# A change to a kernel

A Trainium2 kernel in Tile for eight cores. Each change is traced through the code before it is run; then its result is given, and at the end why.

## The inputs

From the reference program:

~~~python
kernel_name = 'mk_cond_seq_d1_seqx_r2_dfc1d5'
~~~

The reference program's inputs, by name, type and shape, before any split over the cores:

~~~text
x: bfloat16 [64, 128, 1024]
cond_2048: bfloat16 [64, 1024]
L0_cond_W_ada: bfloat16 [2048, 1024]
L0_cond_b_ada: bfloat16 [2048]
L0_cond_Wq: bfloat16 [1024, 1024]
L0_cond_Wkd: bfloat16 [256, 1024]
L0_cond_Wku: bfloat16 [256, 256]
L0_cond_Wvu: bfloat16 [256, 256]
L0_cond_Wo: bfloat16 [1024, 1024]
~~~

## The kernel

This version passes the check below.

~~~python
import numpy as np
import ml_dtypes
import concourse.bass as bass
from concourse import mybir
from concourse.libnrt import PhysicalAddress, get_dma_mask_from_physical, logical_to_physical_core_id
BF = mybir.dt.bfloat16
F32 = mybir.dt.float32
ACT = mybir.ActivationFunctionType
ALU = mybir.AluOpType
AX = mybir.AxisListType.X
GROUPS = [list(range(8))]
NB = 8
U = 2
EPS = 1e-05
def input_shard_spec():
    c8 = ("core_a", "core_b", "hbm")
    return {
        "x": (c8, None, None),
        "L0_cond_W_ada": (c8, None),
        "L0_cond_b_ada": (c8,),
        "L0_cond_Wq": (None, c8),
        "L0_cond_Wo": (c8, None),
    }
def _tables():
    bf = ml_dtypes.bfloat16
    freqs = 1.0 / np.float32(10000.0) ** (np.arange(0, 64, 2, dtype=np.float32) / np.float32(64))
    ang = np.arange(128, dtype=np.float32)[None, :] * freqs[:, None]
    cos = np.tile(np.cos(ang), (4, 1)).astype(bf)
    sin = np.tile(np.sin(ang), (4, 1)).astype(bf)
    neg = np.zeros((128, 4, 128), np.float32)
    for p in range(128):
        if p % 32 < 4:
            neg[p, p % 32, :] = -1.0
    return np.concatenate(
        [np.eye(128, dtype=np.float32).astype(bf), cos, sin, neg.reshape(128, 512).astype(bf)], axis=1
    )
def route(lg, node4):
    me = logical_to_physical_core_id(lg, node4, trn_type="TRN2")
    to = logical_to_physical_core_id(lg - lg % 8, node4, trn_type="TRN2")
    pa = PhysicalAddress.from_phys(to)
    return get_dma_mask_from_physical(me, to), pa.pnc, pa.rid
def kernel(tc, ins, outs):
    nc = tc.nc
    x, cond = ins["x"], ins["cond_2048"]
    w_ada, b_ada = ins["L0_cond_W_ada"], ins["L0_cond_b_ada"]
    wq, wkd = ins["L0_cond_Wq"], ins["L0_cond_Wkd"]
    wku, wvu, wo = ins["L0_cond_Wku"], ins["L0_cond_Wvu"], ins["L0_cond_Wo"]
    out = outs[0]
    tab_d = nc.inline_tensor(_tables())
    with (
        tc.sbuf_pool(name="const", bufs=1) as cp,
        tc.sbuf_pool(name="work", bufs=2) as wp,
        tc.tile_pool(name="psQ", bufs=2, space=bass.MemoryType.PSUM) as psQ,
        tc.tile_pool(name="psO", bufs=2, space=bass.MemoryType.PSUM) as psO,
        tc.tile_pool(name="dram", bufs=1, space=bass.MemoryType.DRAM) as dp,
    ):
        sp_cm = tc.sbuf_pool(name="stage", bufs=1)
        sp = sp_cm.__enter__()
        rank0 = nc.sync.partition_id() == 0
        def qmm(shape, dt=F32):
            return psQ.tile(shape, dt, name="q", tag="q")
        def omm(shape, dt=F32):
            return psO.tile(shape, dt, name="o", tag="o")
        psP_cm = tc.tile_pool(name="psP", bufs=4, space=bass.MemoryType.PSUM)
        psP = psP_cm.__enter__()
        def pmm(shape, dt=F32):
            return psP.tile(shape, dt, name="pp", tag="pp")
        def smm(shape, dt=F32):
            return psS.tile(shape, dt, name="S", tag="S")
        tab = cp.tile([128, 896], BF, name="tab")
        ident_t = cp.tile([128, 128], BF, name="ident")
        ident = ident_t[:]
        negsel = tab[:, 256:768].rearrange("p (j s) -> p j s", j=4)
        ones = cp.tile([128, 64], BF, name="ones")
        epst = cp.tile([128, 1], F32, name="epst")
        cond_s = sp.tile([128, 512], BF, name="cond_s")
        ada_s = sp.tile([128, 2, 1024], BF, name="ada_s")
        b_s = sp.tile([1, 256], BF, name="b_s")
        wq_s = sp.tile([128, 8, 128], BF, name="wq_s")
        wq_mine = [sp.tile([128, n], BF, name=f"wq_mine{i}") for i, n in enumerate((256, 256, 512))]
        wkd_s = sp.tile([128, 2, 1024], BF, name="wkd_s")
        wku_s = sp.tile([128, 2, 256], BF, name="wku_s")
        wvu_s = sp.tile([128, 2, 256], BF, name="wvu_s")
        wo_s = sp.tile([128, 1024], BF, name="wo_s")
        xs = [cp.tile([128, 1024], BF, name=f"x{b}") for b in range(NB)]
        zw = cp.tile([128, 128], BF, name="zw")
        nc.vector.memset(zw[:], 0.0)
        nc.scalar.dma_start(out=ident, in_=tab_d[:, 0:128])
        nc.sync.dma_start(out=cond_s[:], in_=cond[:, :].rearrange("b (h k) -> (b h) k", h=2))
        nc.sync.dma_start(out=ada_s[:, 0], in_=w_ada[0:128, :])
        nc.scalar.dma_start(out=ada_s[:, 1], in_=w_ada[128:256, :])
        nc.scalar.preload_act_table_set("natural_log_exp_and_others")
        nc.sync.dma_start(out=b_s[:], in_=b_ada[:].rearrange("(o k) -> o k", o=1))
        for g in range(4):
            nc.sync.dma_start(
                out=wq_s[32 * g : 32 * g + 32], in_=wq[256 * g : 256 * g + 256, :].rearrange("(b i) k -> i b k", b=8)
            )
        nc.sync.dma_start(out=xs[0][:], in_=x[0, :, :])
        nc.sync.dma_start(out=xs[1][:], in_=x[1, :, :])
        nc.sync.dma_start(out=wkd_s[:, 0], in_=wkd[0:128, :])
        nc.gpsimd.memset(ones[:], 1.0)
        nc.gpsimd.memset(epst[:], EPS)
        mtz = []
        for i in range(2):
            z = cp.tile([128, 128], BF, name=f"mtz{i}")
            nc.gpsimd.memset(z[:], 0.0)
            mtz.append(z)
        man = tc.manual_schedule(engines={mybir.EngineType.PE, mybir.EngineType.DVE, mybir.EngineType.Activation})
        man.__enter__()
        def tp8(dst, src):
            for kc in range(8):
                nc.tensor.transpose(dst[:, kc * 128 : kc * 128 + 128], src[:, kc * 128 : kc * 128 + 128], ident)
        condT = sp.tile([128, 8, 64], BF, name="condT")
        adaT = [sp.tile([128, 8, 128], BF, name=f"adaT{r}") for r in range(2)]
        warm_ps = pmm([128, 512])
        def warm(n):
            for i in range(n):
                nc.tensor.matmul(warm_ps[:, 0:128], lhsT=zw[:], rhs=zw[:], start=True, stop=True)
        warm(24)
        t = pmm([128, 1024], BF)
        for kk in range(4):
            nc.tensor.transpose(t[:, kk * 128 : kk * 128 + 128], cond_s[:, kk * 128 : kk * 128 + 128], ident)
        nc.vector.tensor_copy(
            condT[:].rearrange("p (h k) b -> p k b h", h=2), t[:, 0:512].rearrange("p (k b h) -> p k b h", k=4, h=2)
        )
        pr = pmm([128, 512])
        for r in range(2):
            for hh in range(2):
                t = (pmm if r == 0 else omm)([128, 1024], BF)
                for kk in range(4):
                    kc = hh * 4 + kk
                    nc.tensor.transpose(t[:, kk * 128 : kk * 128 + 128], ada_s[:, r, kc * 128 : kc * 128 + 128], ident)
                dst = adaT[r][:, hh * 4 : hh * 4 + 4, :]
                tv = t[:, 0:512].rearrange("p (k o) -> p k o", k=4)
                if hh == 0:
                    nc.scalar.copy(dst, tv)
                else:
                    nc.vector.tensor_copy(dst, tv)
        for r in range(2):
            o = pr[:, r * 64 : r * 64 + 64]
            for kc in range(8):
                nc.tensor.matmul(o, lhsT=adaT[r][:, kc, :], rhs=condT[:, kc, :], start=(kc == 0), stop=False)
            mm = nc.tensor.matmul(o, lhsT=b_s[:, r * 128 : r * 128 + 128], rhs=ones[0:1, 0:64], start=False, stop=True)
        pdone = mm
        wqt = [pmm([128, 1024], BF), qmm([128, 1024], BF)]
        for blk in range(8):
            nc.tensor.transpose(wqt[blk // 4][:, blk % 4 * 128 : blk % 4 * 128 + 128], wq_s[:, blk, :], ident)
        for i in range(2):
            nc.scalar.copy(wq_mine[i][:], wqt[0][:, i * 256 : i * 256 + 256])
        xhs, hTs, Q, B, lnt = {}, {}, {}, {}, {}
        def bn_half(b, s, end=True):
            if s == 0:
                st = wp.tile([128, 2, 6], F32, name="st", bufs=3)
                mv = wp.tile([128, 2], F32, name="mv", bufs=3)
                rs = wp.tile([128, 1], F32, name="rs", bufs=3)
                lnt[b] = mv, rs, st
            mv, rs, st = lnt[b]
            nc.vector.bn_stats(st[:, s, :], xs[b][:, s * 512 : s * 512 + 512])
            return bn_end(b) if s == 1 and end else None
        def bn_end(b):
            mv, rs, st = lnt[b]
            return nc.vector.bn_aggr(mv[:], st[:])
        def bn(b):
            bn_half(b, 0)
            return bn_half(b, 1)
        def rstd(b):
            mv, rs, _ = lnt[b]
            nc.scalar.activation(rs[:], mv[:, 1:2], ACT.Ln, bias=epst[:])
            nc.scalar.activation(rs[:], rs[:], ACT.Exp, scale=-0.5)
        def xhat(b):
            mv, rs, _ = lnt.pop(b)
            xh = xhs[b] = wp.tile([128, 1024], BF, name="xh", bufs=3)
            nc.vector.tensor_scalar(xh[:], xs[b][:], mv[:, 0:1], rs[:], op0=ALU.subtract, op1=ALU.mult)
        proj = cp.tile([128, 8, 2, 8], F32, name="proj")
        mod = cp.tile([128, 8, 2, 8], F32, name="mod")
        pcopy = nc.vector.tensor_copy(proj[:].rearrange("p s r b -> p r s b"), pr[:, 0:128].rearrange("p (r s b) -> p r s b", r=2, s=8))
        bn_half(0, 0)
        nc.vector.tensor_copy(wq_mine[2][:], wqt[1][:, 0:512])
        gate = bn_half(0, 1)
        modw = mod[:].rearrange("p s r b -> p s (r b)")
        wqT = [cp.tile([128, 8, n, 128], BF, name=f"wqT{i}") for i, n in enumerate((2, 2, 4))]
        wqd = [w[:].rearrange("p r c m -> p r (c m)") for w in wqT]
        with tc.collective(replica_groups=GROUPS, shared_outs=[modw] + wqd, sems=4) as cc:
            inc = cc.remote_dma_broadcast_einops(
                modw, proj[:].rearrange("p s r b -> p s (r b)"), remote_sem=cc.sems[0], rearrange="R P S F -> S P R F"
            )
            incs = [
                cc.remote_dma_broadcast_einops(wqd[h], wq_mine[h][:], remote_sem=cc.sems[1 + h], repeat="R p f -> S p R f")
                for h in range(3)
            ]
            cc.wait_inc(cc.sems[0], inc, acquire=[modw])
            for h in range(3):
                cc.wait_inc(cc.sems[1 + h], incs[h], acquire=[wqd[h]])
        def late_load(out, in_, after):
            ld = nc.sync.dma_start(out=out, in_=in_)
            tc.add_manual_dep(
                ld.ins, after.ins.name,
                mybir.DependencyInfo(mybir.DependencyClass.Sync, mybir.DependencyReason.DATA), reason="exchange first",
            )
        late_load(wkd_s[:, 1], wkd[128:256, :], pdone)
        warm(8)
        rstd(0)
        late_load(wku_s[:], wku[:, :].rearrange("(r p) k -> p r k", p=128), gate)
        late_load(wvu_s[:], wvu[:, :].rearrange("(r p) k -> p r k", p=128), gate)
        late_load(tab[:, 0:768], tab_d[:, 128:896], gate)
        late_load(xs[2][:], x[2, :, :], gate)
        late_load(wo_s[:], wo[:, :], gate)
        for b in range(3, NB):
            late_load(xs[b][:], x[b, :, :], gate)
        wkdT = cp.tile([128, 8, 256], BF, name="wkdT")
        wkuT = cp.tile([128, 2, 2, 4, 32], BF, name="wkuT")
        wvuT = cp.tile([128, 2, 256], BF, name="wvuT")
        woT = cp.tile([128, 8, 8, 128], BF, name="woT")
        modf = mod[:].rearrange("p R r b -> p (R r) b")
        modA = cp.tile([128, 8, 8], F32, name="modA")
        modB = modf[:, 8:16, :]
        def wkd_prep(r):
            t = pmm([128, 1024], BF)[:]
            tp8(t, wkd_s[:, r, :])
            tv = t.rearrange("p (k o) -> p k o", k=8)
            nc.scalar.copy(wkdT[:, :, r * 128 : r * 128 + 128], tv)
        def wkv_prep():
            t = pmm([128, 1024], BF)[:]
            for r in range(2):
                for c in range(2):
                    lo = (c * 2 + r) * 128
                    nc.tensor.transpose(t[:, lo : lo + 128], wku_s[:, r, c * 128 : c * 128 + 128], ident)
                    nc.tensor.transpose(t[:, 512 + lo : 640 + lo], wvu_s[:, r, c * 128 : c * 128 + 128], ident)
            for c in range(2):
                nc.vector.tensor_copy(
                    wkuT[:, c].rearrange("p f g i -> p g f i"),
                    t[:, c * 256 : c * 256 + 256].rearrange("p (g f i) -> p g f i", g=4, f=2),
                )
            nc.vector.tensor_copy(wvuT[:], t[:, 512:1024].rearrange("p (c o) -> p c o", c=2))
        wo_mine = sp.tile([128, 8, 128], BF, name="wo_mine")
        wop = sp.tile([128, 8, 4, 32], BF, name="wop")
        def wo_perm():
            wv = wo_s[:].rearrange("p (g j f i) -> p f j g i", g=4, j=4, f=2)
            for f in range(2):
                nc.gpsimd.tensor_copy(wop[:, f * 4 : f * 4 + 4], wv[:, f])
        def wo_gather():
            t = omm([128, 1024], BF)
            tp8(t, wop[:].rearrange("p c g i -> p (c g i)"))
            nc.scalar.copy(wo_mine[:], t[:].rearrange("p (c n) -> p c n", c=8))
            dst = woT[:].rearrange("p r c n -> p r (c n)")
            with tc.collective(replica_groups=GROUPS, shared_outs=[dst], sems=1) as cc:
                inc = cc.remote_dma_broadcast_einops(
                    dst, wo_mine[:].rearrange("p c n -> p (c n)"), remote_sem=cc.sems[0], repeat="R p f -> S p R f"
                )
                cc.wait_inc(cc.sems[0], inc, acquire=[dst])
        def tr_pe1(b, mk):
            hTs[b] = wp.tile([128, 8, 128], BF, name="hT")
            t = mk([128, 1024], BF)
            tp8(t, xhs[b][:])
            return t
        def tr_mod1(b, t):
            for kc in range(8):
                nc.scalar.activation(
                    hTs[b][:, kc, :], t[:, kc * 128 : kc * 128 + 128], ACT.Identity,
                    scale=modA[:, kc, b : b + 1], bias=modB[:, kc, b : b + 1],
                )
        def tr(b, mk=qmm):
            tr_mod1(b, tr_pe1(b, mk))
        def tr_pe(b, mk, cut=4):
            hTs[b] = wp.tile([128, 8, 128], BF, name="hT")
            ts = [mk([128, 1024], BF), mk([128, 1024], BF)]
            for kc in range(8):
                i, k = (0, kc) if kc < cut else (1, kc - cut)
                nc.tensor.transpose(ts[i][:, k * 128 : k * 128 + 128], xhs[b][:, kc * 128 : kc * 128 + 128], ident)
            return ts
        def tr_mod(b, ts, cut=4):
            for kc in range(8):
                i, k = (0, kc) if kc < cut else (1, kc - cut)
                src, dst = ts[i][:, k * 128 : k * 128 + 128], hTs[b][:, kc, :]
                if i == 0:
                    nc.vector.tensor_scalar(dst, src, modA[:, kc, b : b + 1], modB[:, kc, b : b + 1], op0=ALU.mult, op1=ALU.add)
                else:
                    nc.scalar.activation(dst, src, ACT.Identity, scale=modA[:, kc, b : b + 1], bias=modB[:, kc, b : b + 1])
        def q_mm(b, h, jj):
            alloc(b)
            if jj == 0:
                qps[b, h] = qmm([128, 512])
            w = wqT[jj] if h == 0 else wqT[2][:, :, 2 * jj : 2 * jj + 2]
            for f in range(2):
                c0 = (f * 2 + jj) * 128
                for kc in range(8):
                    nc.tensor.matmul(
                        qps[b, h][:, c0 : c0 + 128], lhsT=w[:, kc, f, :], rhs=hTs[b][:, kc, :], start=(kc == 0), stop=(kc == 7)
                    )
            if jj == 1:
                nc.scalar.copy(Q[b]["q"][:, :, 2 * h : 2 * h + 2, :], qps.pop((b, h))[:].rearrange("p (f j t) -> p f j t", f=2, j=2))
        qps = {}
        def q_j(b, h):
            q_mm(b, h, 0), q_mm(b, h, 1)
        def kd(b):
            alloc(b)
            ps = qmm([128, 512])
            for r in range(2):
                for kc in range(8):
                    nc.tensor.matmul(
                        ps[:, r * 128 : r * 128 + 128], lhsT=wkdT[:, kc, r * 128 : r * 128 + 128],
                        rhs=hTs[b][:, kc, :], start=(kc == 0), stop=(kc == 7),
                    )
            nc.scalar.copy(Q[b]["ckv"][:], ps[:, 0:256].rearrange("p (r t) -> p r t", r=2))
        def alloc(b):
            if b in Q:
                return
            Q[b] = dict(
                q=wp.tile([128, 2, 5, 128], BF, name="q_s", bufs=3),
                ckv=wp.tile([128, 2, 128], BF, name="ckv"),
                v=wp.tile([128, 256], BF, name="v_s", bufs=3),
                c=wp.tile([128, 2, 5, 128], BF, name="cq", bufs=3),
                s=wp.tile([128, 2, 5, 128], BF, name="sq", bufs=3),
                r=wp.tile([128, 2, 5, 128], BF, name="qr", bufs=3),
            )
        def kv(b):
            ckv = Q[b]["ckv"]
            ps = qmm([128, 512])
            for f in range(2):
                for c in range(2):
                    nc.tensor.matmul(
                        ps[:, f * 128 : f * 128 + 128], lhsT=wkuT[:, c, f].rearrange("p g i -> p (g i)"),
                        rhs=ckv[:, c, :], start=(c == 0), stop=(c == 1),
                    )
            for c in range(2):
                nc.tensor.matmul(ps[:, 256:512], lhsT=ckv[:, c, :], rhs=wvuT[:, c, :], start=(c == 0), stop=(c == 1))
            nc.scalar.copy(Q[b]["q"][:, :, 4, :], ps[:, 0:256].rearrange("p (f t) -> p f t", f=2))
            nc.scalar.copy(Q[b]["v"][:], ps[:, 256:512])
        def rope(b, lo, hi):
            q, c, s_, r = (Q[b][k][:, :, lo:hi] for k in "qcsr")
            cosb = tab[:, 0:128].unsqueeze(1).unsqueeze(1).to_broadcast([128, 2, hi - lo, 128])
            sinb = tab[:, 128:256].unsqueeze(1).unsqueeze(1).to_broadcast([128, 2, hi - lo, 128])
            nc.vector.tensor_tensor(c, q, cosb, op=ALU.mult)
            nc.vector.tensor_tensor(s_, q, sinb, op=ALU.mult)
            nc.vector.tensor_tensor(r[:, 0], c[:, 0], s_[:, 1], op=ALU.subtract)
            nc.vector.tensor_tensor(r[:, 1], c[:, 1], s_[:, 0], op=ALU.add)
        def sc(b):
            qr = Q[b]["r"]
            S = smm([128, 4, 4, 128])
            for j in range(4):
                for f in range(2):
                    for g in range(4):
                        p = slice(32 * g, 32 * g + 32)
                        nc.tensor.matmul(
                            S[:, g, j, :], lhsT=qr[p, f, j, :], rhs=qr[p, f, 4, :],
                            start=(f == 0), stop=(f == 1), tile_position=(32 * g, 0),
                        )
            mz = mtz[b % 2]
            nc.vector.reduce_max(mz[:].rearrange("p (g j) -> p g j", g=4)[:, :, 0:4], S[:], axis=AX)
        def mtr(b):
            t = qmm([128, 1024], BF)
            nc.tensor.transpose(t[:, 0:128], mtz[b % 2][:], ident)
            mT = B[b, "m"] = wp.tile([128, 128], BF, name="mT")
            nc.vector.tensor_copy(mT[:], t[:, 0:128])
        def stx(b):
            qr, mT = Q[b]["r"], B[b, "m"]
            ST = smm([128, 4, 4, 128])
            for f in range(2):
                for g in range(4):
                    p = slice(32 * g, 32 * g + 32)
                    nc.tensor.matmul(
                        ST[:, g].rearrange("p j t -> p (j t)"), lhsT=qr[p, f, 4, :],
                        rhs=qr[p, f, 0:4, :].rearrange("p j t -> p (j t)"),
                        start=(f == 0), stop=(f == 1), tile_position=(32 * g, 0),
                    )
            for j in range(4):
                for g in range(4):
                    p = slice(32 * g, 32 * g + 32)
                    nc.tensor.matmul(
                        ST[:, g, j, :], lhsT=negsel[p, j, :], rhs=mT[p, :],
                        start=False, stop=(j == 3), tile_position=(32 * g, 0), skip_group_check=True,
                    )
            P = B[b, "P"] = wp.tile([128, 4, 512], BF, name="P")
            STf = ST[:].rearrange("p g j t -> p g (j t)")
            for cs in (slice(0, 256), slice(256, 512)) if b == NB - 1 else (slice(0, 512),):
                nc.scalar.activation(P[:, :, cs], STf[:, :, cs], ACT.Exp, scale=0.125)
        def pv(b):
            v_s, P = Q[b]["v"], B[b, "P"]
            sums = omm([128, 512])
            for g in range(4):
                nc.tensor.matmul(
                    sums[32 * g : 32 * g + 32, :], lhsT=ones[:, 0:32], rhs=P[:, g, :],
                    start=True, stop=True, tile_position=(0, 32 * g),
                )
            if b == NB - 2:
                Ys = [qmm([128, 512])[:] for _ in range(2)]
            else:
                Y = smm([128, 4, 512])
                Ys = [Y[:, 0], Y[:, 1]]
            for dh in range(2):
                for g in range(4):
                    nc.tensor.matmul(
                        Ys[dh][32 * g : 32 * g + 32, :], lhsT=v_s[:, g * 64 + dh * 32 : g * 64 + dh * 32 + 32],
                        rhs=P[:, g, :], start=True, stop=True, tile_position=(0, 32 * g),
                    )
            lns = wp.tile([128, 512], F32, name="lns")
            nc.scalar.activation(lns[:], sums[:], ACT.Ln)
            nc.scalar.activation(lns[:], lns[:], ACT.Exp, scale=-1.0)
            yT = B[b, "y"] = wp.tile([128, 2, 4, 128], BF, name="yT", bufs=3)
            if b == NB - 2:
                for dh in range(2):
                    nc.vector.tensor_tensor(yT[:, dh].rearrange("p j t -> p (j t)"), Ys[dh], lns[:], op=ALU.mult)
                return
            nc.vector.tensor_tensor(
                yT[:].rearrange("p f j t -> p f (j t)"), Y[:, 0:2, :], lns[:].unsqueeze(1).to_broadcast([128, 2, 512]), op=ALU.mult
            )
        def pv_half(b, h):
            v_s, P = Q[b]["v"], B[b, "P"]
            if h == 0:
                B[b, "y"] = wp.tile([128, 2, 4, 128], BF, name="yT", bufs=3)
                B[b, "l"] = wp.tile([128, 512], F32, name="lns")
                ab, c = qmm([128, 512]), qmm([128, 512])
                sm, y0, y1 = ab[:, 0:256], ab[:, 256:512], c[:, 0:256]
            else:
                Y = smm([128, 4, 512])
                sm, y0, y1 = Y[:, 2, 0:256], Y[:, 0, 0:256], Y[:, 1, 0:256]
            cs = slice(256 * h, 256 * h + 256)
            for dst, lh in ((sm, lambda g: ones[:, 0:32]), (y0, lambda g: v_s[:, g * 64 : g * 64 + 32]), (y1, lambda g: v_s[:, g * 64 + 32 : g * 64 + 64])):
                for g in range(4):
                    nc.tensor.matmul(
                        dst[32 * g : 32 * g + 32, :], lhsT=lh(g), rhs=P[:, g, cs], start=True, stop=True, tile_position=(0, 32 * g)
                    )
            B[b, "h", h] = sm, y0, y1
        def norm_half(b, h):
            sm, y0, y1 = B[b, "h", h]
            cs = slice(256 * h, 256 * h + 256)
            lns = B[b, "l"][:, cs]
            nc.scalar.activation(lns, sm, ACT.Ln)
            nc.scalar.activation(lns, lns, ACT.Exp, scale=-1.0)
            for dh, y in enumerate((y0, y1)):
                nc.vector.tensor_tensor(B[b, "y"][:, dh, 2 * h : 2 * h + 2].rearrange("p j t -> p (j t)"), y, lns, op=ALU.mult)
        ots = {}
        ops = {}
        def o_mm(b, n, lo, hi):
            yT = B[b, "y"]
            if lo == 0:
                ops[b, n] = omm([128, 512])
            for k in range(lo, hi):
                dh, j = k % 2, k // 2
                nc.tensor.matmul(
                    ops[b, n][:], lhsT=yT[:, dh, j, :], rhs=woT[:, 4 * n : 4 * n + 4, dh * 4 + j, :],
                    start=(k == 0), stop=(k == 7),
                )
        def o_fin(b, n):
            if n == 0:
                ots[b] = wp.tile([128, 1024], BF, name="ot", bufs=NB)
            cs = slice(n * 512, n * 512 + 512)
            nc.vector.tensor_tensor(ots[b][:, cs], ops.pop((b, n))[:], xs[b][:, cs], op=ALU.add)
            if b in SPLIT:
                send(b, n * 512, n * 512 + 512)
            elif n == 1:
                send(b, 0, 1024)
        def o(b, n, hook=None):
            o_mm(b, n, 0, 4)
            if hook is not None:
                hook()
            o_mm(b, n, 4, 8)
            o_fin(b, n)
        def o_quarter(b, q, mk):
            if b == NB - 1 and q == 0:
                ots[b] = wp.tile([128, 1024], BF, name="ot", bufs=NB)
            yT, ps = B[b, "y"], mk([128, 512])[:, 0:256]
            def mm(lo, hi):
                for k in range(lo, hi):
                    dh, j = k // 2 % 2, k // 4 * 2 + k % 2
                    nc.tensor.matmul(
                        ps, lhsT=yT[:, dh, j, :], rhs=woT[:, 2 * q : 2 * q + 2, dh * 4 + j, :],
                        start=(k == 0), stop=(k == 7),
                    )
            def fin():
                cs = slice(q * 256, q * 256 + 256)
                nc.vector.tensor_tensor(ots[b][:, cs], ps, xs[b][:, cs], op=ALU.add)
                send_own(b, cs.start, cs.stop)
                send_rest(b, cs.start)
            return mm, fin
        SPLIT = (NB - 4, NB - 3, NB - 2, NB - 1)
        HBM = 4
        recvs = {}
        def recv_make(rp):
            for b in range(NB):
                t = (
                    dp.tile([7, 128, 1024], BF, name=f"recv{b}")[:] if b < HBM
                    else rp.tile([128, 7, 1024], BF, name=f"recv{b}")[:].rearrange("p r d -> r p d")
                )
                cuts = {NB - 1: (0, 256, 512, 768, 1024), NB - 2: (0, 512, 768, 1024)}.get(b, (0, 512, 1024) if b in SPLIT else (0, 1024))
                for lo, hi in zip(cuts, cuts[1:]):
                    recvs[b, lo] = (len(recvs), t[:, :, lo:hi])
        outv = out[:, :, :].rearrange("(r b) t d -> b r t d", b=NB)
        def send_own(b, lo, hi):
            nc.sync.dma_start(out=out[b, :, lo:hi], in_=ots[b][:, lo:hi], cond=rank0, cond_hint=True)
        def send_rest(b, lo):
            k, recv = recvs[b, lo]
            src = ots[b][:, lo : lo + recv.shape[2]]
            full = recv if b < HBM else recv.rearrange("r p d -> p r d")
            for arm in tc.SwitchCoreId([mybir.EngineType.Pool], n=256):
                rank = arm.logical % 8
                if rank == 0:
                    gc.wait_entry_barrier(synchronizes=[full])
                    tot = sum(bin(route(arm.logical + r, arm.node_id_4)[0]).count("1") for r in range(1, 8))
                    gc.wait_inc(gc.sems[k], tot, acquire=[full])
                else:
                    mask, pid, rid = route(arm.logical, arm.node_id_4)
                    done = gc.sems[len(recvs) + (bin(mask).count("1") == 16)] if b in SPLIT else None
                    gc.remote_dma(
                        recv[rank - 1], src, remote_sem=gc.sems[k], local_sem=done, pid=pid, routing_id=rid, dma_engine_mask=mask
                    )
                    if done is not None:
                        last = k == len(recvs) - 1
                        gc.wait_inc(done, bin(mask).count("1"), acquire_for_writing=[src], block_collective=last)
        def send_out(b, lo, hi):
            _, recv = recvs[b, lo]
            if b < HBM:
                nc.sync.dma_start(out=outv[b, 1:8, :, lo:hi], in_=recv, cond=rank0, cond_hint=True)
            else:
                nc.sync.dma_start(
                    out=outv[b, 1:8, :, lo:hi].rearrange("r t d -> t r d"), in_=recv.rearrange("r p d -> p r d"), cond=rank0, cond_hint=True
                )
        def send(b, lo, hi):
            send_own(b, lo, hi), send_rest(b, lo), send_out(b, lo, hi)
        bn_half(1, 0)
        xhat(0)
        wkd_prep(0)
        bn_half(1, 1, end=False)
        warm(5)
        wkd_prep(1)
        t0 = tr_pe(0, omm, 5)
        warm(6)
        nc.vector.tensor_scalar_add(modA[:], modf[:, 0:8, :], 1.0)
        bn_end(1)
        tr_mod(0, t0, 5)
        rstd(1), xhat(1)
        kd(0)
        q_mm(0, 0, 0)
        t1 = tr_pe(1, omm)
        tr_mod(1, t1)
        q_mm(0, 0, 1)
        kd(1)
        wkv_prep()
        psP_cm.__exit__(None, None, None)
        psS_cm = tc.tile_pool(name="psS", bufs=1, space=bass.MemoryType.PSUM)
        psS = psS_cm.__enter__()
        wo_perm()
        rope(0, 0, 2)
        q_j(0, 1)
        bn(2)
        kv(0)
        rstd(2)
        rope(0, 2, 5)
        xhat(2)
        q_j(1, 0)
        wo_gather()
        sp_cm.__exit__(None, None, None)
        rp_cm = tc.sbuf_pool(name="recv", bufs=1)
        recv_make(rp_cm.__enter__())
        gcm = tc.collective(
            replica_groups=GROUPS,
            shared_outs=[r if r.space == bass.MemoryType.DRAM else r.rearrange("r p d -> p r d") for _, r in recvs.values()],
            sems=len(recvs) + 2, alternate_barrier_sems=True,
        )
        gc = gcm.__enter__()
        for b in range(NB):
            last = b == NB - 1
            sc(b)
            if b == 0:
                bn(3)
                kv(1)
                tr(2, mk=omm)
                q_j(1, 1)
                mtr(0)
            elif b == 1:
                o(0, 0)
                o_mm(0, 1, 0, 2)
                mtr(1)
                rope(2, 0, 2)
            elif b < NB - 2:
                tr(b + 2)
                rope(b + 1, 0, 2)
                o_mm(b - 2, 1, 2 if b == 2 else 0, 8)
                o_mm(b - 1, 0, 0, 2)
                mtr(b)
                o_fin(b - 2, 1)
                o_mm(b - 1, 0, 2, 8), o_fin(b - 1, 0)
            elif not last:
                kv(b + 1)
                q_j(b + 1, 0)
                mtr(b)
                rope(b + 1, 0, 2)
                q_mm(b + 1, 1, 0)
            else:
                o(b - 1, 0)
                a, c = o_quarter(b - 1, 2, omm), o_quarter(b - 1, 3, omm)
                a[0](0, 3)
                mtr(b)
            stx(b)
            if b + 3 < NB and b > 0:
                bn(b + 3)
            if b == 0:
                rope(1, 0, 5)
                rstd(3), xhat(3)
                q_j(2, 0)
            elif b == 1:
                q_j(2, 1)
                rope(2, 2, 5)
            elif b < NB - 2:
                q_j(b + 1, 1), kv(b + 1)
                rope(b + 1, 2, 5)
            elif not last:
                q_mm(b + 1, 1, 1)
                rope(b + 1, 2, 5)
                o(b - 1, 0)
            if last:
                a[0](3, 8)
                pv_half(b, 0)
                a[1]()
                norm_half(b, 0)
                c[0](0, 3)
                pv_half(b, 1)
                c[0](3, 8)
                norm_half(b, 1)
                c[1]()
                send_out(b - 1, 512, 768)
                break
            pv(b)
            if b + 3 < NB and b > 0:
                rstd(b + 3), xhat(b + 3)
            if b == 0:
                kd(2)
                tr(3)
                kv(2)
            elif b + 3 < NB:
                kd(b + 2), q_j(b + 2, 0)
            elif b + 2 < NB:
                kd(b + 2), o(b - 1, 1)
            else:
                o(b - 1, 1)
        qs = [o_quarter(NB - 1, q, qmm if q in (1, 2) else omm) for q in range(4)]
        qs[0][0](0, 4), qs[1][0](0, 4)
        qs[0][0](4, 8), qs[0][1]()
        send_out(NB - 2, 768, 1024)
        qs[1][0](4, 8), qs[1][1]()
        qs[2][0](0, 8), qs[2][1]()
        send_out(NB - 1, 0, 256)
        qs[3][0](0, 8), qs[3][1]()
        for q in range(1, 4):
            send_out(NB - 1, q * 256, q * 256 + 256)
        gcm.__exit__(None, None, None)
        rp_cm.__exit__(None, None, None)
        psS_cm.__exit__(None, None, None)
        man.__exit__(None, None, None)
~~~

## The check

Each version is built for the chip and then run in the instruction-level simulator with its race detector on. The run must end, and the outputs must be finite and agree with the reference within bounds. A version can fail by a data race, a semaphore race, a deadlock, NaN or inf, wrong values, a read of memory that it has not written, or a refusal by the build. The simulator fills memory that was never written with NaN and refuses most reads of bytes that still belong to an earlier tile. Tile gives a tile its slot at its first write; tiles of one tag take their slots in the order in which the code first writes them, while other ready work may be reordered; a deadlock over slots is found when the kernel is built. The race detector takes semaphore waits and drains, with what follows from them, as order. Queue order serves between TensorE's matmuls and transposes, except in the row-tile case below; on another engine it does not order a compute instruction's write after an earlier compute instruction's read, whatever the distance. It also counts as data races, when nothing orders them, two engines on one PSUM bank and 32-partition quadrant, reads included; two matmuls from different row tiles of one tiling mode into one bank and quadrant; and two Pool instructions in which different Q7 cores both read or both write the same 16 partitions, the cores being counted from each operand's start partition. A wait on an engine's compute instruction covers its earlier compute instructions. Most reads of SBUF or PSUM bytes last written under another tensor's name are refused, padding included.

## Change 1, to the kernel above

~~~diff
--- before.py
+++ after.py
@@ -50,17 +50,21 @@
     with (
         tc.sbuf_pool(name="const", bufs=1) as cp,
         tc.sbuf_pool(name="work", bufs=2) as wp,
-        tc.tile_pool(name="psQ", bufs=2, space=bass.MemoryType.PSUM) as psQ,
-        tc.tile_pool(name="psO", bufs=2, space=bass.MemoryType.PSUM) as psO,
+        tc.tile_pool(name="psQ", bufs=1, space=bass.MemoryType.PSUM) as psQ,
+        tc.tile_pool(name="psO", bufs=1, space=bass.MemoryType.PSUM) as psO,
         tc.tile_pool(name="dram", bufs=1, space=bass.MemoryType.DRAM) as dp,
     ):
         sp_cm = tc.sbuf_pool(name="stage", bufs=1)
         sp = sp_cm.__enter__()
         rank0 = nc.sync.partition_id() == 0
+        turn = dict(q=0, o=0)
+        def bank(pool, tag, shape, dt):
+            turn[tag] ^= 1
+            return pool.tile(shape, dt, name=tag, tag=f"{tag}{turn[tag]}")
         def qmm(shape, dt=F32):
-            return psQ.tile(shape, dt, name="q", tag="q")
+            return bank(psQ, "q", shape, dt)
         def omm(shape, dt=F32):
-            return psO.tile(shape, dt, name="o", tag="o")
+            return bank(psO, "o", shape, dt)
         psP_cm = tc.tile_pool(name="psP", bufs=4, space=bass.MemoryType.PSUM)
         psP = psP_cm.__enter__()
         def pmm(shape, dt=F32):
~~~

### Trace

1. The diff, hunk by hunk.
   - `psQ` and `psO` go from `bufs=2` to `bufs=1`.
   - `turn` and `bank` are added: each call flips a bit and uses tag `q0`/`q1` or `o0`/`o1`.
   - `qmm` and `omm` now call `bank`. Shapes, dtypes and every call site stay as they were.

2. Space. Each pool had one tag with two slots and now has two tags with one slot each. Every tile is one bank: [128, 512] F32 is 2 KiB, and [128, 1024] BF is 2 KiB. That gives psQ 2 banks and psO 2 banks, with psP 4 and later psS 4 ([128, 4, 4, 128] F32 is 8 KiB). The total is 8 banks, exactly as many as PSUM has, so the space question closes.

3. What changes in slot order. Under the shared tag, a new tile could take whichever of two slots was free. Under the alternating tags, call n must take the slot of call n-2, even when the slot of call n-1 is free. Question: is there a call whose first write comes before the last read of the tile two calls back?

4. The q sequence, first trips. `wqt[1]` is q call 1, `kd(0)` 2, `q_mm(0,0,0)` 3. Call 3 stays open across `tr_pe(1, omm)`, which uses no q tile. `q_mm(0,0,1)` ends it with `nc.scalar.copy(... qps.pop((b, h)) ...)`, then `kd(1)` is call 4 and `q_j(0,1)` is call 5. The following `kv(0)`, `q_j(1,0)`, `kv(1)`, `q_j(1,1)`, `mtr(0)`, `q_j(2,0)`, `kd(2)`, `tr(3)`, `kv(2)` each contain their own evacuation. Call n-2 is therefore read in code before call n is written. The q side holds through trip 1.

5. The o sequence, prologue. Calls 1 and 2 are the r=1 `adaT` tiles, copied at once. Calls 3 and 4 are `t0`, read by `tr_mod(0, t0, 5)` before `t1` (5, 6) is written. `tr_mod(1, t1)` reads those before `wo_gather` (7). In trip 0, `tr(2, mk=omm)` is 8 and `sums` in `pv(0)` is 9. Each of these is read before its slot comes round again.

6. Trip b=1. `o(0, 0)` makes call 10 and finishes it with `o_fin`. `o_mm(0, 1, 0, 2)` makes call 11, `ops[0, 1]`, with tag `o1` (odd calls give 1), and leaves the accumulation open. `pv(1)` makes `sums`, call 12, tag `o0`, read by the `ACT.Ln` activation in the same `pv`. `kd(3)` and `q_j(3, 0)` use no o tile.

7. Trip b=2, in code order:
   - `tr(b + 2)` uses q, and `rope(3, 0, 2)` uses DVE only.
   - `o_mm(b - 2, 1, 2 if b == 2 else 0, 8)` completes the sums in call 11.
   - `o_mm(b - 1, 0, 0, 2)` makes call 13, tag `o1`, the slot of call 11.
   - `mtr(b)` does a PE transpose, then `nc.vector.tensor_copy(mT[:], t[:, 0:128])`.
   - `o_fin(b - 2, 1)` is the DVE add that reads `ops.pop((0, 1))`, the last read of call 11.
   
   So call 13 is first written before call 11 is last read.

8. Can another order rescue it? `tc.manual_schedule` names PE, DVE and Activation, so these engines keep the written order. The first matmul of call 13 on PE must wait for the DVE add in `o_fin(0, 1)`. On DVE that add stands behind the `mT` copy of `mtr(2)`. The copy needs the transpose of `mtr(2)`, which on PE stands behind the matmul of call 13. The cycle is matmul 13 → add → `mT` copy → transpose → matmul 13. Nothing outside the cycle can free tag `o1`. Before the change call 13 could take the slot of call 12, freed by `Ln`, so the edge to the add did not exist.

9. Remaining places. The same shape returns at b=3: `o_mm(1, 1, 0, 8)`, then `o_mm(2, 0, 0, 2)`, before `o_fin(1, 1)`. Those two are consecutive calls there, with different tags, so no cycle arises from that pair. New operands: none. The banks written remain PSUM written by PE and read by ACT and DVE, which the Trainium skill's PSUM page allows.

10. Weighing. No race, stale read or space fault appears. The certain fault is the slot cycle of step 8, independent of data or timing, and it should be met when slots are assigned during the build. The forecast is a deadlock over tag `o1`. The remaining doubt is how strictly the manual schedule holds PE and DVE to code order.

Verdict before the run: it deadlocks (chance of passing: 4 in 100).

### Result

The version deadlocked.

~~~text
concourse.bass_interp.DeadlockException: Deadlock detected!
Tile o_1125 (needed by I-1126, InstMatmult from kernel.py::444) is waiting for a slot of tag 'o1' of pool 'psO' (bufs=1); all of that tag's slots are held by o_900.
If the tiles on a line above must be live at the same time, raise bufs= for their tag or give some of them another tag.
Core 0, ins I-1127, InstMatmult from kernel.py::444 deadlocked waiting for instruction I-1126, InstMatmult from kernel.py::444 to start in instruction I-1127
Core 0, ins I-1129, InstMatmult from kernel.py::356 deadlocked waiting for instruction I-1127, InstMatmult from kernel.py::444 to start in instruction I-1129
Core 0, ins I-1131, InstTensorCopy from kernel.py::358 deadlocked waiting for instruction I-1129, InstMatmult from kernel.py::356 to complete in instruction I-1131
Core 0, ins I-1132, InstTensorTensor from kernel.py::452 deadlocked waiting for instruction I-1131, InstTensorCopy from kernel.py::358 to start in instruction I-1132
Core 0, ins I-1133, InstDMACopy from kernel.py::494 deadlocked waiting for instruction I-1132, InstTensorTensor from kernel.py::452 to complete in instruction I-1133
Core 0, ins I-1134, BassTileSwitchBlock from kernel.py::499 deadlocked waiting for instruction I-1132, InstTensorTensor from kernel.py::452 to complete in instruction I-1134
Core 0, ins I-1423, InstDMACopy from kernel.py::517 deadlocked waiting for instruction I-1262, InstRemoteWaitInc from kernel.py::504 to complete in instruction I-1423
Core 0, ins I-1423, InstDMACopy from kernel.py::517 deadlocked waiting for instruction I-1259, InstRemoteWaitInc from kernel.py::504 to complete in instruction I-1423
Core 0, ins I-1423, InstDMACopy from kernel.py::517 deadlocked 
~~~

## Trying a fix

Steps 7 and 8 found this fault: `o_1125` is call 13, `o_900` call 11, and I-1126, I-1127, I-1129, I-1131 and I-1132 form the cycle. The repair must put `o_fin(b - 2, 1)` before `o_mm(b - 1, 0, 0, 2)`, which keeps the alternating tags.

~~~diff
--- before.py
+++ after.py
@@ -581,7 +581,7 @@
                 rope(b + 1, 0, 2)
                 o_mm(b - 2, 1, 2 if b == 2 else 0, 8)
+                o_fin(b - 2, 1)
                 o_mm(b - 1, 0, 0, 2)
                 mtr(b)
-                o_fin(b - 2, 1)
                 o_mm(b - 1, 0, 2, 8), o_fin(b - 1, 0)
             elif not last:
~~~

The add in `o_fin(0, 1)` then needs only matmuls already ahead on PE, so call 13 waits for a reader that precedes it. Recounting o calls 14 to 32 and the remaining q calls, including `pv_half` and the four final quarters, finds each tile two calls back read in code first. Bank totals and the order of sends stay. The risk is the earlier add and send in trips 2 to 5; Tile orders their accesses, so it weighs little. Chance of passing: 92 in 100.

The patched version passed the check.

The run confirms the reorder: the patched version passed, though it was not run on a chip. The patch cures the fault and keeps the change whole. In trip b=2 call 13 waits for the add, which now stands before it in the code. The patch moves the add ahead of the `mT` copy in trips 3 to 5 too, where no cycle called for it. "The repair must put" is too strong: call 13 on `o0` would also break the cycle.

## Why change 1 failed

The deciding rule comes from the message and the code: a tag with `bufs=1` has one slot, so a tile's first write waits until the tile two calls back has been read for the last time. Before the change, one tag with two slots let call 13 take the slot of `sums` in `pv(1)`, freed by its `ACT.Ln` read.

On a chip. The build stops while the instructions are being ordered, so no program exists and nothing reaches a chip.

On a chip. The build stops while the instructions are being ordered, so no program exists and nothing reaches a chip.

The trace in hindsight. Steps 7 and 8 decided it and hold: the first placed a first write before a last read on one slot, the second closed the cycle. Step 8 rested on `tc.manual_schedule` keeping written order. Step 10 left open how strictly PE and DVE are held to it, and the message settles that for this chain: transpose and add each wait for an earlier instruction of their own engine to start. The patched version passed with the same tags and flips, and the kernel before the change passed with the same written order, so the fault lay in the two together.

To carry over. When a shared two-slot tag is split into alternating one-slot tags, count the calls and check, for every tile left open across other allocations, that its last read does not wait, directly or through other instructions, for the first write two calls later. A read that stands later in the code than that write is not a fault by itself; under a manual schedule, include the engine order between those two points, which can close the cycle.
